# A change to a kernel

A Trainium2 kernel in raw Bass. Each change is traced through the code before it is run; then its result is given, and at the end why.

## The inputs

From the reference program:

~~~python
kernel_name = 'mk_flamingo_gated_d1_seqx_r4_17a505'
~~~

The reference program's inputs, by name, type and shape:

~~~text
x: float32 [8, 112, 256]
ctx_1024: float32 [8, 375, 256]
g_xattn: float32 [1]
g_ffn: float32 [1]
L0_ffn_gate_w: float32 [8, 256]
L0_ffn_gate_b: float32 [8]
L0_ffn_w1: float32 [8, 1024, 256]
L0_ffn_b1: float32 [8, 1024]
L0_ffn_w2: float32 [8, 256, 1024]
L0_ffn_b2: float32 [8, 256]
~~~

## The kernel

This version passes the check below. Parts that the changes do not touch are left out, as marked.

~~~python
from contextlib import ExitStack
import concourse.bass as bass
from concourse import mybir
P = 128
ALU = mybir.AluOpType
ACT = mybir.ActivationFunctionType
AX_X = mybir.AxisListType.X
F32 = mybir.dt.float32
BF16 = mybir.dt.bfloat16
F16 = mybir.dt.float16
I32 = mybir.dt.int32
U32 = mybir.dt.uint32
EPS = 1e-5
B, S, D = 8, 112, 256
CTX = 375
E, H = 8, 1024
TOKENS = B * S
KD, KH = D // P, H // P
CC, CR = 3, CTX // 3
SPARE = P - CR
CT = KD * CC * P
DL = D + 2 * E
CW = CT + CC * DL
ROW = D + 4
MEAN, VAR, RSTD, VEPS, X0 = 0, 1, 2, 3, 4
RAW = X0 + D
SL = S + E
CHUNKS = TOKENS // P
WARM = 10
AHEAD = 4
EARLY = 3
# ... lines 32 to 38 stand in the diff
NOWHERE = 65536.0
def gated_cross_attention_moe(nc, x, x_rest, ctx, small, w1t, w2t, b2, out):
    x2_dram = nc.dram_tensor("x2_rows", (TOKENS, ROW), F32, kind="Internal").ap()
    with ExitStack() as stack:
        def sb(name, shape, dt=F32):
            return stack.enter_context(nc.sbuf_tensor(name, shape, dt))
        def ps(name, shape):
            return stack.enter_context(nc.psum_tensor(name, shape, F32))
        def sem(name):
            return stack.enter_context(nc.semaphore(name))
        w1 = sb("w1", [P, E, KD * H])
        w2 = sb("w2", [P, E, KH * D])
        b2b = sb("b2b", [P, E * D])
        smalls = sb("smalls", [P, SMALL])
        gw, gb = smalls[:, 0:KD * E], smalls[:, KD * E:(KD + 1) * E]
        b1, gates = smalls[:, (KD + 1) * E:SMALL - 2], smalls[:, SMALL - 2:SMALL]
        tg = sb("tg", [P, 2])
        region = sb("region", [P, B * CW])
        cxs = region[:, :].rearrange("p (b n) -> p b n", b=B)
        cxT, cx = cxs[:, :, 0:CT], cxs[:, :, CT:CW]
        hid = region[:, 0:2 * H].rearrange("p (q n) -> p q n", q=2)
        hidT = region[:, 2 * H:4 * H].rearrange("p (q k n) -> p q k n", q=2, k=KH)
# ... lines 61 to 74 stand in the diff
        stats = sb("stats", [P, 6])
        stats2 = sb("stats2", [P, 6])
        mv = sb("mv", [P, B, 5])
# ... lines 78 to 80 left out
        ident = sb("ident", [P, P])
        tri = sb("tri", [P, S], BF16)
        ones = sb("ones", [P, P], BF16)
        iota_r = sb("iota_r", [P, P], BF16)
# ... lines 85 to 91 left out
        idw = sb("idw", [P, B])
        upto = sb("upto", [P, C, C])
        lg = sb("lg", [P, B, E])
        cand = sb("cand", [P, B, E])
        mx = sb("mx", [P, B])
        first = sb("first", [P, B])
# ... lines 98 to 104 stand in the diff
        base = sb("base", [P, B], I32)
        key = sb("key", [P, B])
        pick_r = sb("pick_r", [P, B, P], BF16)
# ... lines 108 to 110 left out
        from_row0 = sb("from_row0", [P, C], U32)
        to_row0 = sb("to_row0", [P, C], U32)
        empty0 = sb("empty0", [P, C])
# ... lines 114 to 117 left out
        flags = sb("flags", [P, C, MAX_OVER])
# ... lines 119 to 121 left out
        before = sb("before", [P, MAX_OVER, C])
        before_n = sb("before_n", [P, MAX_OVER, C])
        ej = sb("ej", [P, MAX_OVER])
        sj = sb("sj", [P, MAX_OVER])
        cj = sb("cj", [P, MAX_OVER])
# ... lines 127 to 144 stand in the diff
        cx_in = [sem(f"cx_in{b}") for b in range(B)]
        w1_in = [sem(f"w1_in{e}") for e in range(E)]
        w2_in = [sem(f"w2_in{e}") for e in range(E)]
        pool_step = sem("pool_step")
        ident_ok, gmean_ok, consts_ok = sem("ident_ok"), sem("gmean_ok"), sem("consts_ok")
        still_ok, gw_sum_ok = sem("still_ok"), sem("gw_sum_ok")
        tg_ok, veps_ok = sem("tg_ok"), sem("veps_ok")
        s1_ok, stats_ok, rstd_ok, xn_ok = sem("s1_ok"), sem("stats_ok"), sem("rstd_ok"), sem("xn_ok")
        xnT_done, xnT_ok = sem("xnT_done"), sem("xnT_ok")
        sc_done, gel_ok = sem("sc_done"), sem("gel_ok")
# ... lines 155 to 167 stand in the diff
        tok0_done, rows0_ok, to_rows0_ok = sem("tok0_done"), sem("rows0_ok"), sem("to_rows0_ok")
        picks_ok, tok_done, tok_read = sem("picks_ok"), sem("tok_done"), sem("tok_read")
        rows_ok, ctrl_ok = sem("rows_ok"), sem("ctrl_ok")
        cnt_read = sem("cnt_read")
        first_in = [sem("first_in0"), sem("first_in1")]
# ... lines 173 to 175 left out
        xgn_ok, xgT_done, xgT_ok = sem("xgn_ok"), sem("xgT_done"), sem("xgT_ok")
        h_done = sem("h_done")
        h0_ok, h1_ok = sem("h0_ok"), sem("h1_ok")
        hT_done = sem("hT_done")
        hTa_ok, hTd_ok = sem("hTa_ok"), sem("hTd_ok")
        y_done, base_ok, o_ok = sem("y_done"), sem("base_ok"), sem("o_ok")
# ... lines 182 to 184 left out
        def _(sp):
# ... lines 186 to 191 left out
            def load_expert(e):
                sp.dma_start(w1[:, e, :], w1t[e]).then_inc(w1_in[e], 16)
                sp.dma_start(w2[:, e, :], w2t[e]).then_inc(w2_in[e], 16)
# ... lines 195 to 202 left out
            sp.dma_start(x2[:, HEAD:B, :], x_rest).then_inc(x_in[3], 16)
# ... lines 204 to 207 left out
                load_context(b)
            load_expert(0)
# ... lines 210 to 222 stand in the diff
            pool.wait_ge(pool_step, 1)
            pool.affine_select(out=ident[:], in_=ident[:], compare_op=ALU.not_equal, fill=1.0, base=0,
                               pattern=[[-1, P]], channel_multiplier=1).then_inc(ident_ok, 1)
            pool.memset(g_mean[:], 1.0 / D).then_inc(gmean_ok, 1)
            pool.memset(power[:], -0.5).then_inc(pool_step, 1)
            pool.memset(eps[:], EPS).then_inc(pool_step, 1)
            pool.wait_ge(pool_step, 3)
# ... lines 230 to 235 left out
            def of_x(b):
                pool.wait_ge(stats_ok, b + 1)
                inverse_std(mv[0:S, b, :]).then_inc(rstd_ok, 1)
            def std_of_x(b):
                pool.wait_ge(rstd_ok, b + 1)
                pool.tensor_tensor(mv[0:S, b, 4:5], mv[0:S, b, 3:4], mv[0:S, b, 2:3], ALU.mult).then_inc(std_ok, 1)
            def of_x2(b):
                pool.wait_ge(stats2_ok, b + 1)
                inverse_std(x2[0:S, b, MEAN:X0]).then_inc(rstd2_ok, 1)
            def pick(b, group):
# ... lines 246 to 258 stand in the diff
            for b in range(2):
# ... lines 260 to 265 stand in the diff
                               pattern=[[1, S]], channel_multiplier=-1).then_inc(consts_ok, 1)
            pool.iota(iota_r[:], [[1, P]], base=0, channel_multiplier=0,
                      allow_small_or_imprecise_dtypes=True).then_inc(consts_ok, 1)
            pool.iota(iota_e[:], [[-1, E]], base=E, channel_multiplier=0,
                      allow_small_or_imprecise_dtypes=True).then_inc(consts_ok, 1)
            pool.iota(iota_c[:], [[-1, C]], base=C, channel_multiplier=0,
                      allow_small_or_imprecise_dtypes=True).then_inc(pool_step, 1)
# ... lines 273 to 280 left out
            pool.iota(idw[:], [[S, B]], base=1, channel_multiplier=1,
                      allow_small_or_imprecise_dtypes=True).then_inc(consts_ok, 1)
            pool.iota(row_1[:], [[0, 1]], base=1, channel_multiplier=1,
                      allow_small_or_imprecise_dtypes=True).then_inc(consts_ok, 1)
            pool.memset(upto[:], 1.0).then_inc(pool_step, 1)
            pool.wait_ge(pool_step, 7)
            pool.memset(iota_c0[:, 0:1], float(E)).then_inc(consts_ok, 1)
            pool.memset(iota_c0[:, 1:2], -1.0).then_inc(consts_ok, 1)
# ... lines 289 to 295 stand in the diff
                of_x2(b)
                if b < 2:
                    of_x(b + 6)
                    std_of_x(b + 6)
# ... lines 300 to 319 stand in the diff
                    bounds_check=TOKENS - 1, oob_is_err=False)
            def scatter(rows, idx):
                return pool.indirect_dma_start(
                    out=out, out_offset=bass.IndirectOffsetOnAxis(ap=idx, axis=0), in_=rows, in_offset=None,
# ... lines 324 to 330 stand in the diff
                gather(xg[:, j, :], from_row0[:, j:j + 1]).then_inc(landed, 16)
            pool.wait_ge(rows_ok, 1)
            pool.wait_ge(ctrl_ok, 1)
            n_over = pool.value_load(ctrl[0:1, 2 * MAX_OVER:2 * MAX_OVER + 1], min_val=0, max_val=MAX_OVER)
# ... lines 335 to 363 left out
        def _(act):
# ... lines 365 to 388 left out
            def gate_share(b):
                scored = sc_ps[b % 2][0:CR, 0:CC * SL].rearrange("p (c n) -> p c n", c=CC)
                act.wait_ge(cx_in[b], 16)
                act.activation(cx[0:CR, b, :].rearrange("p (c n) -> p c n", c=CC)[:, :, D:D + E], scored[:, :, S:SL],
                               ACT.Copy).then_inc(cg_ok, 1)
            def x_share(b):
                act.wait_ge(at_done, b + 1)
                act.wait_ge(std_ok, b + 1)
                act.activation(x2[0:S, b, RAW:ROW + E], at_ps[b % 2][0:S, D + E:DL], ACT.Copy,
                               scale=mv[0:S, b, 4:5]).then_inc(xl_ok, 1)
# ... lines 399 to 415 stand in the diff
            xnT_copy(0)
            xnT_copy(1)
# ... lines 418 to 420 left out
            for b in range(B):
                if b + 1 < B:
                    spare_rows(b + 1)
                if b + 2 < B:
                    xnT_copy(b + 2)
# ... lines 426 to 439 stand in the diff
                for k in pairs:
                    act.wait_ge(hT_done, 4 * j + k + 1)
# ... lines 442 to 450 stand in the diff
                    j = 2 * t + q
                    relu(j, q, j - 1)
                    xgT_copy(j + 1, 1 - q)
            relu(E, 0, E - 1)
            def h0_copy(m, q):
                act.wait_ge(h_done, 2 * m + 1)
                act.activation(hid[:, q, 0:H // 2], h_ps[0][:], ACT.Copy).then_inc(h0_ok, 1)
# ... lines 458 to 475 left out
        def _(dve):
# ... lines 477 to 483 left out
            def norm_x(b):
                dve.wait_ge(rstd_ok, b + 1)
                dve.tensor_scalar(xn[0:S, b, :], x2[0:S, b, X0:RAW], mv[0:S, b, 0:1], mv[0:S, b, 2:3],
                                  ALU.subtract, ALU.mult).then_inc(xn_ok, 1)
            def centre_gates(q):
                dve.wait_ge(gm_done, 1)
                dve.tensor_tensor(xnT[:, q, :].rearrange("p (k n) -> p k n", k=KD)[:, :, S:SL],
# ... lines 491 to 510 stand in the diff
                    dve.wait_ge(stats2_ok, b)
                dve.bn_stats(stats2[0:S, :], x2[0:S, b, X0:RAW]).then_inc(s2_ok, 1)
            def join_x2(b):
                dve.wait_ge(s2_ok, b + 1)
                dve.bn_aggr(x2[0:S, b, MEAN:MEAN + 2], stats2[0:S, :]).then_inc(stats2_ok, 1)
            def residual(b):
                add_attention(b)
                stats_x2(b)
# ... lines 519 to 530 stand in the diff
            def largest(b, n, group):
                dve.wait_ge(lg_ok, b + n)
                dve.tensor_reduce(mx[0:S, b:b + n], lg[0:S, b:b + n], AX_X, ALU.max).then_inc(mx_ok, 1)
            def candidates(b, n, group):
                dve.wait_ge(mx_ok, group)
                for c in range(b, b + n):
                    dve.scalar_tensor_tensor(out=cand[0:S, c, :], in0=lg[0:S, c, :], scalar=mx[0:S, c:c + 1],
                                             in1=iota_e[0:S, :], op0=ALU.is_equal, op1=ALU.mult).then_inc(cand_ok, 1)
            def first_one(b, n, group):
                dve.wait_ge(cand_ok, b + n)
                dve.tensor_reduce(first[0:S, b:b + n], cand[0:S, b:b + n], AX_X, ALU.max).then_inc(first_ok, 1)
            def one_hot(b, n, group):
                dve.wait_ge(first_ok, group)
                classes = iota_c0 if b < EARLY else iota_c
# ... lines 545 to 553 stand in the diff
                largest(b, n, group)
# ... lines 555 to 578 stand in the diff
            stats_x(0)
            dve.wait_ge(small_in, 16)
            dve.tensor_tensor(gw_sum[:], gw[:, 0:E], gw[:, E:KD * E], ALU.add).then_inc(gw_sum_ok, 1)
# ... lines 582 to 591 left out
            stats_x(5)
            norm_x(4)
# ... lines 594 to 631 stand in the diff
            dve.wait_ge(empty0_ok, 1)
            dve.scalar_tensor_tensor(out=to_row0[:], in0=tok0_ps[:, 0:C], scalar=-1.0, in1=empty0[:], op0=ALU.add,
                                     op1=ALU.add).then_inc(to_rows0_ok, 1)
            steps = [0]
            def step(instruction):
                instruction.then_inc(dve_step, 1)
                steps[0] += 1
# ... lines 639 to 648 stand in the diff
                step(dve.tensor_tensor(before[:], over_upto[:].unsqueeze(1).to_broadcast([P, MAX_OVER, C]),
                                       iota_j[:].unsqueeze(2).to_broadcast([P, MAX_OVER, C]), ALU.is_le))
                step(dve.tensor_reduce(ej[:], before[:], AX_X, ALU.add))
                step(dve.tensor_tensor(before_n[:], before[:], over[:].unsqueeze(1).to_broadcast([P, MAX_OVER, C]),
                                       ALU.mult))
# ... lines 654 to 687 left out
            def norm_block(j, q, rows, later=True):
                if later:
                    dve.wait_ge(xgT_done, j - 1)
                dve.tensor_scalar(xgn[:, q, :], rows[:, X0:ROW], rows[:, MEAN:MEAN + 1], rows[:, RSTD:RSTD + 1],
                                  ALU.subtract, ALU.mult).then_inc(xgn_ok, 1)
            def relu_pair(j, q, e, k):
                dve.wait_ge(hT_done, 4 * j + k + 1)
                for r in range(2):
                    dve.tensor_scalar(hidT[:, q, 2 * k + r, :], hT_ps[k][:, r * P:(r + 1) * P],
                                      b1[:, bass.ds(e * KH + 2 * k + r, 1)], 0.0, ALU.add,
                                      ALU.max).then_inc(hTd_ok, 1)
            def relu(j, q, e):
# ... lines 700 to 725 stand in the diff
            with dve.Fori(0, E // 2 - 2) as t:
                for r in range(2):
                    j = 2 * t + r + 1
                    relu(j + 1, r, j)
# ... lines 730 to 781 left out
        def _(pe):
            def turn_xn(b):
# ... lines 784 to 786 left out
                for k in range(KD):
                    mm = pe.transpose(xnT_ps[:, k * S:(k + 1) * S], xn[0:S, b, k * P:(k + 1) * P], ident[0:S, 0:S])
                mm.then_inc(xnT_done, 1)
            def scores(b):
# ... lines 791 to 794 left out
                for c in range(CC):
                    for k in range(KD):
                        mm = pe.matmul(sc_ps[b % 2][:, c * SL:(c + 1) * SL],
# ... lines 798 to 800 left out
            def attend(b):
# ... lines 802 to 805 left out
                for c in range(CC):
                    mm = pe.matmul(at_ps[b % 2][0:S, 0:DL], gel[:, b % 2, c * S:(c + 1) * S],
# ... lines 808 to 810 left out
            def same_batch(b, n, **flags):
                return pe.matmul(ranks(b)[0:S, b * C:(b + n) * C], tri[0:S, :], flat[:, b * C:(b + n) * C], **flags)
            def running(b, n, **flags):
                pe.wait_ge(cum_ok, b + n - 1)
                return pe.matmul(ranks(b)[0:S, b * C:(b + n) * C], ones[0:S, 0:S],
                                 cum[0:S].rearrange("p b e -> p (b e)")[:, b * C:(b + n) * C], **flags)
# ... lines 817 to 850 stand in the diff
                    if part % 2 == 1:
                        mm.then_inc(hT_done, 1)
            def down(j, q, e, parts=range(KH), y=y_ps):
                for part in parts:
                    pe.wait_ge((hTa_ok, hTd_ok)[part // 2 % 2], 4 * j + part // 4 * 2 + part % 2 + 1)
                    mm = pe.matmul(y[:, 0:D], hidT[:, q, part, :], w2[:, e, part * D:(part + 1) * D],
                                   start=(part == 0), stop=(part == KH - 1))
                if part == KH - 1:
                    mm.then_inc(y_done, 1)
# ... lines 860 to 873 left out
            keep_warm(2)
            pe.wait_ge(gwc_ok, 2)
# ... lines 876 to 933 stand in the diff
                down(j, j % 2, j - 1)
            def up_over(m, q, e, later=True):
                pe.wait_ge(xgT_ok, BLOCKS + m + 1)
                for n, read in enumerate((h0_ok, h1_ok)):
                    if later:
                        pe.wait_ge(read, m)
                    for k in range(KD):
                        mm = pe.matmul(h_ps[n][:], xgT[:, q, k * P:(k + 1) * P],
# ... lines 942 to 944 left out
            def turn_hidden(m, q):
# ... lines 946 to 949 left out
                for k in range(KH // 2):
                    for r in range(2):
                        mm = pe.transpose(hT_ps[k][:, r * P:(r + 1) * P],
# ... lines 953 to 1029 left out
~~~

## The check

Each version is built for the chip and then run in the instruction-level simulator with its race detector on. The run must end, and the outputs must be finite and agree with the reference within bounds. A version can fail by a data race, a semaphore race, a deadlock, NaN or inf, wrong values, a read of memory that it has not written, or a refusal by the build. The simulator fills memory that was never written with NaN and refuses most reads of bytes that still belong to an earlier tile.

## Change 1, to the kernel above

~~~diff
--- before.py
+++ after.py
@@ -32,7 +32,8 @@
 HEAD = 3
 C = E + 1
 BLOCKS = C
-MAX_OVER = CHUNKS - 1
+MAX_OVER = CHUNKS
+SMALL_BLOCK = 64
 SLOTS = MAX_OVER * C
 SMALL = KD * E + E + E * KH + 2
 LEAST = -3.4e38
@@ -61,14 +62,16 @@
         xg = region[:, 4 * H:4 * H + (BLOCKS + 2) * ROW].rearrange("p (j n) -> p j n", j=BLOCKS + 2)
         xgn = region[:, 7 * H:7 * H + 2 * D].rearrange("p (q n) -> p q n", q=2)
         xgT = region[:, 7 * H + 2 * D:7 * H + 4 * D].rearrange("p (q n) -> p q n", q=2)
-        xn2 = w2[:, E - 1, 0:EARLY * D].rearrange("p (b n) -> p b n", b=EARLY)
         gel = w1[:, E - 1, 0:2 * CC * S].rearrange("p (q n) -> p q n", q=2)
-        pick_x = w1[:, E - 1, H:H + EARLY * P].rearrange("p (b n) -> p b n", b=EARLY)
+        yT = w1[:, E - 1, 2 * CC * S:2 * CC * S + KD * SMALL_BLOCK]
+        pick_s = w1[:, E - 1, H:H + EARLY * SMALL_BLOCK].rearrange("p (b n) -> p b n", b=EARLY)
+        pick_x = w1[:, E - 1, H + EARLY * SMALL_BLOCK:H + EARLY * SMALL_BLOCK + (B - EARLY) * P]
+        pick_x = pick_x.rearrange("p (b n) -> p b n", b=B - EARLY)
         xn = w1[:, E - 2, 0:B * D].rearrange("p (b n) -> p b n", b=B)
+        xn2 = xn
         x2 = sb("x2", [P, B, ROW + E])
         xnT = w2[:, E - 1, H:H + 2 * KD * SL].rearrange("p (q n) -> p q n", q=2)
-        g_mean = sb("g_mean", [P, P])
-        still = sb("still", [P, P])
+        g_mean, still = w2[:, E - 1, 0:P], w2[:, E - 1, P:2 * P]
         gw_sum = sb("gw_sum", [P, E])
         pick_r0 = sb("pick_r0", [P, B, P], F16)
         pick_e0 = sb("pick_e0", [P, B, C], F16)
@@ -98,7 +101,10 @@
         oh = sb("oh", [P, B, C], BF16)
         rk = sb("rk", [P, B, C])
         rank = sb("rank", [P, B])
-        is_e0 = sb("is_e0", [P, EARLY])
+        is_e0 = sb("is_e0", [P, B])
+        far = sb("far", [P, EARLY])
+        cnt = sb("cnt", [P, C])
+        cnt_add = sb("cnt_add", [P, C])
         cum = sb("cum", [P, B, C], BF16)
         rank_i = sb("rank_i", [P, B], I32)
         rmod = sb("rmod", [P, B])
@@ -127,18 +133,21 @@
         ctrl = sb("ctrl", [P, 2 * MAX_OVER + 1], I32)
         banks = [ps(f"bank{i}", [P, 512]) for i in range(8)]
         xnT_ps, rk_ps = banks[0], banks[7]
-        xg0_ps = [banks[2], banks[0]]
+        xs_ps = banks[2]
+        x1_ps = [banks[0], banks[4]]
+        hTs_ps = banks[5]
         at_ps = banks[3:5]
         gm_ps = banks[7]
         sc_ps = [banks[1], banks[5]]
-        tok0_ps, tok_ps = banks[0], banks[1]
+        tok0_ps, tok_ps = banks[7], banks[1]
         cnt_ps = tok_ps[:, 2 * SLOTS:2 * SLOTS + C]
         h_ps = banks[0:2]
         hT_ps = banks[2:6]
         y_ps, xgT_ps = banks[6], banks[7]
+        yT_ps, ys_ps = banks[6], banks[0]
         y_over_ps = banks[7]
         def ranks(b):
-            return {3: banks[6], 6: banks[1], B - 1: banks[6]}.get(b, rk_ps)
+            return {EARLY: banks[6], 6: banks[1]}.get(b, rk_ps)
         x_in = [sem("x_in0"), sem("x_in1"), sem("x_in2"), sem("x_in3")]
         small_in, b2_in = sem("small_in"), [sem("b2_in0"), sem("b2_in1")]
         cxT_in = [sem("cxT_in0"), sem("cxT_in1"), sem("cxT_in2")]
@@ -155,13 +164,15 @@
         at_done, x2_ok = sem("at_done"), sem("x2_ok")
         s2_ok, stats2_ok, rstd2_ok, xn2_ok = sem("s2_ok"), sem("stats2_ok"), sem("rstd2_ok"), sem("xn2_ok")
         gm_done, gwc_ok = sem("gm_done"), sem("gwc_ok")
-        cg_ok, xl_ok, spare_ok, last_l_ok = sem("cg_ok"), sem("xl_ok"), sem("spare_ok"), sem("last_l_ok")
+        cg_ok, xl_ok, spare_ok = sem("cg_ok"), sem("xl_ok"), sem("spare_ok")
         x2_stored = sem("x2_stored")
         dve_step = sem("dve_step")
         lg_ok, mx_ok, cand_ok = sem("lg_ok"), sem("mx_ok"), sem("cand_ok")
         first_ok, oh_ok, is_e0_ok, empty0_ok = sem("first_ok"), sem("oh_ok"), sem("is_e0_ok"), sem("empty0_ok")
         rk_done, rank_read, rank_ok = sem("rk_done"), sem("rank_read"), sem("rank_ok")
-        pick_x_ok, picks0_ok, placed = sem("pick_x_ok"), sem("picks0_ok"), sem("placed")
+        pick_s_ok, picks0_ok, placed = sem("pick_s_ok"), sem("picks0_ok"), sem("placed")
+        pick_mid_ok, pick_end_ok, yT_done, yT_ok = sem("pick_mid_ok"), sem("pick_end_ok"), sem("yT_done"), sem("yT_ok")
+        rank0_ok, far_ok, cnt_ok = sem("rank0_ok"), sem("far_ok"), sem("cnt_ok")
         pick_last_ok, place_last_ok, cnt_done = sem("pick_last_ok"), sem("place_last_ok"), sem("cnt_done")
         cum_ok = sem("cum_ok")
         std_ok, half_done, half_ok = sem("std_ok"), sem("half_done"), sem("half_ok")
@@ -210,13 +221,14 @@
             sp.dma_start(b2b[:, 0:D], b2[0:D].partition_broadcast(P)).then_inc(b2_in[0], 16)
             load_expert(1)
             sp.wait_ge(xnT_done, B)
-            sp.wait_ge(xgT_done, 1)
-            sp.wait_ge(first_in[1], 16)
+            sp.wait_ge(xgT_done, 2)
             sp.wait_ge(xg_in[0], 16)
             load_expert(2)
             sp.dma_start(b2b[:, D:E * D], b2[D:E * D].partition_broadcast(P)).then_inc(b2_in[1], 16)
-            for e in range(3, E):
+            for e in range(3, E - 1):
                 load_expert(e)
+            sp.wait_ge(y_done, 1)
+            load_expert(E - 1)
         @block.gpsimd
         def _(pool):
             pool.memset(ident[:], 0.0).then_inc(pool_step, 1)
@@ -246,13 +258,18 @@
                 pool.wait_ge(rank_ok, group)
                 pool.tensor_scalar(pick_r0[0:S, b, :], iota_r[0:S, :], rank[0:S, b:b + 1], None,
                                    ALU.is_equal).then_inc(picks0_ok, 1)
+            def pick_expert_0(b):
+                pool.wait_ge(rank_ok, 2)
+                pool.wait_ge(is_e0_ok, 3)
+                pool.tensor_scalar(pick_x[0:S, b - EARLY, :], iota_r[0:S, :], rank[0:S, b:b + 1], is_e0[0:S, b:b + 1],
+                                   ALU.is_equal, ALU.mult).then_inc(pick_mid_ok, 1)
             def place():
-                n = B - 1
-                pool.wait_ge(oh_ok, 5)
+                n = B - 2
+                pool.wait_ge(oh_ok, 3)
                 pool.tensor_tensor(pick_e0[0:S, 0:n, :], oh[0:S, 0:n, :],
                                    idw[0:S, 0:n].unsqueeze(2).to_broadcast([S, n, C]), ALU.mult).then_inc(placed, 1)
             def running_count(b):
-                pool.wait_ge(oh_ok, max(1, b - 2))
+                pool.wait_ge(oh_ok, 1 if b <= EARLY else 2 if b == EARLY + 1 else 3)
                 if b >= 2:
                     pool.wait_ge(cum_ok, b - 1)
                 pool.tensor_tensor(cum[0:S, b, :], cum[0:S, b - 1, :], oh[0:S, b - 1, :], ALU.add).then_inc(cum_ok, 1)
@@ -260,6 +277,8 @@
                 of_x(b)
             for b in range(2):
                 std_of_x(b)
+            of_x(2)
+            std_of_x(2)
             pool.memset(ones[:], 1.0).then_inc(pool_step, 1)
             pool.wait_ge(pool_step, 4)
             pool.affine_select(out=tri[:], in_=ones[:, 0:S], compare_op=ALU.is_gt, fill=0.0, base=0,
@@ -289,7 +308,10 @@
             pool.affine_select(out=upto[:], in_=upto[:], compare_op=ALU.is_ge, fill=0.0, base=0,
                                pattern=[[1, C], [-1, C]], channel_multiplier=0).then_inc(consts_ok, 1)
             pool.memset(cum[:, 0, :], 0.0).then_inc(consts_ok, 1)
-            for b in range(2, 6):
+            pool.memset(cnt_add[:], 0.0).then_inc(pool_step, 1)
+            pool.wait_ge(pool_step, 8)
+            pool.memset(cnt_add[:, 0:1], float(P - SMALL_BLOCK)).then_inc(consts_ok, 1)
+            for b in range(3, 6):
                 of_x(b)
                 std_of_x(b)
             for b in range(4):
@@ -300,20 +322,20 @@
             for b in range(1, EARLY + 1):
                 running_count(b)
             of_x2(4)
+            pick(0, 1)
+            pick(1, 1)
             running_count(4)
-            pick(0, 1)
+            pick(2, 1)
             of_x2(5)
-            pick(1, 1)
-            pick(2, 1)
             running_count(5)
             running_count(6)
+            place()
             of_x2(6)
             of_x2(7)
-            pick(3, 2)
-            pick(4, 2)
-            running_count(7)
-            place()
-            pick(5, 3)
+            for b in range(EARLY, 6):
+                pick_expert_0(b)
+            for b in range(EARLY, 6):
+                pick(b, 2)
             def gather(to, idx):
                 return pool.indirect_dma_start(
                     out=to, out_offset=None, in_=x2_dram, in_offset=bass.IndirectOffsetOnAxis(ap=idx, axis=0),
@@ -324,7 +346,7 @@
                     bounds_check=TOKENS - 1, oob_is_err=False)
             pool.wait_ge(x2_stored, 16 * B)
             pool.wait_ge(rows0_ok, 1)
-            for j in (1, 2, 0, *range(3, BLOCKS)):
+            for j in (2, 0, 1, *range(3, BLOCKS)):
                 if j >= 4:
                     pool.wait_ge(xg_in[j % 2], 16 * (j // 2 - 1))
                 landed = first_in[j] if j < 2 else xg_in[j % 2]
@@ -399,17 +421,28 @@
             def store_x2(b):
                 act.wait_ge(rstd2_ok, b + 1)
                 act.dma_start(x2_dram[b * S:(b + 1) * S, :], x2[0:S, b, 0:ROW]).then_inc(x2_stored, 16)
-            def expert_0():
+            def pick_early():
                 act.wait_ge(is_e0_ok, 1)
                 for b in range(EARLY):
                     act.wait_ge(picks0_ok, b + 1)
-                    act.activation(pick_x[0:S, b, :], pick_r0[0:S, b, :], ACT.Copy,
-                                   scale=is_e0[0:S, b:b + 1]).then_inc(pick_x_ok, 1)
+                    act.activation(pick_s[0:S, b, :], pick_r0[0:S, b, 0:SMALL_BLOCK], ACT.Copy,
+                                   scale=is_e0[0:S, b:b + 1]).then_inc(pick_s_ok, 1)
+            def small_copy():
+                act.wait_ge(xgT_done, 1)
+                act.activation(xgT[:, 0, 0:KD * SMALL_BLOCK], xs_ps[:, 0:KD * SMALL_BLOCK], ACT.Copy).then_inc(xgT_ok, 1)
+            def small_relu(k):
+                act.wait_ge(hT_done, k + 1)
+                for part in (2 * k, 2 * k + 1):
+                    act.activation(hidT[:, 0, part, 0:SMALL_BLOCK], hTs_ps[:, part * SMALL_BLOCK:(part + 1) * SMALL_BLOCK],
+                                   ACT.Relu, bias=b1[:, part:part + 1]).then_inc((hTa_ok, hTd_ok)[k % 2], 1)
+            def yT_copy():
+                act.wait_ge(yT_done, 1)
+                act.activation(yT, yT_ps[:, 0:KD * SMALL_BLOCK], ACT.Copy).then_inc(yT_ok, 1)
             def first_halves():
                 act.wait_ge(half_done, 1)
-                act.activation(xgT[:, 0, 0:P], xg0_ps[0][:, 0:P], ACT.Copy).then_inc(half_ok, 1)
-                act.wait_ge(xgT_done, 1)
-                act.activation(xgT[:, 0, P:2 * P], xg0_ps[1][:, 0:P], ACT.Copy).then_inc(xgT_ok, 1)
+                act.activation(xgT[:, 1, 0:P], x1_ps[0][:, 0:P], ACT.Copy).then_inc(half_ok, 1)
+                act.wait_ge(xgT_done, 2)
+                act.activation(xgT[:, 1, P:2 * P], x1_ps[1][:, 0:P], ACT.Copy).then_inc(xgT_ok, 1)
             def xgT_copy(j, q, turned=xgT_ps):
                 act.wait_ge(xgT_done, j + 1)
                 act.activation(xgT[:, q, :], turned[:, 0:D], ACT.Copy).then_inc(xgT_ok, 1)
@@ -426,14 +459,19 @@
                 if b + 1 < B:
                     gelu(b + 1)
                     gate_share(b + 1)
-                    x_share(b)
                 if b == B - 2:
-                    expert_0()
+                    pick_early()
+                x_share(b)
                 if b >= 1:
                     store_x2(b - 1)
-                if b == B - 1:
-                    first_halves()
+            small_copy()
+            small_relu(0)
+            small_relu(1)
             store_x2(B - 1)
+            small_relu(2)
+            small_relu(3)
+            yT_copy()
+            first_halves()
             def relu(j, q, e, later=True, pairs=(0, 2)):
                 if later:
                     act.wait_ge(y_done, j - 1)
@@ -442,9 +480,7 @@
                     for r in range(2):
                         act.activation(hidT[:, q, 2 * k + r, :], hT_ps[k][:, r * P:(r + 1) * P], ACT.Relu,
                                        bias=b1[:, bass.ds(e * KH + 2 * k + r, 1)]).then_inc((hTa_ok, hTd_ok)[k % 2], 1)
-            relu(0, 0, 0, later=False, pairs=range(4))
-            xgT_copy(1, 1)
-            relu(1, 1, 0, later=False)
+            relu(1, 1, 0, later=False, pairs=range(4))
             xgT_copy(2, 0)
             with act.Fori(1, E // 2) as t:
                 for q in range(2):
@@ -491,20 +527,10 @@
                                   gw.rearrange("p (k e) -> p k e", k=KD),
                                   gm_ps[:, 0:E].unsqueeze(1).to_broadcast([P, KD, E]), ALU.subtract).then_inc(gwc_ok, 1)
             def add_attention(b):
-                n = D + E if b < B - 1 else D
                 dve.wait_ge(at_done, b + 1)
-                if b < B - 1:
-                    dve.wait_ge(xl_ok, b + 1)
-                dve.scalar_tensor_tensor(out=x2[0:S, b, X0:X0 + n], in0=at_ps[b % 2][0:S, 0:n], scalar=tg[0:S, 0:1],
-                                         in1=x2[0:S, b, X0:X0 + n], op0=ALU.mult, op1=ALU.add).then_inc(x2_ok, 1)
-            def add_last_logits():
-                b = B - 1
-                dve.wait_ge(std_ok, B)
-                dve.tensor_scalar(x2[0:S, b, RAW:ROW + E], at_ps[b % 2][0:S, D + E:DL], mv[0:S, b, 4:5], None,
-                                  ALU.mult).then_inc(xl_ok, 1)
-                dve.wait_ge(xl_ok, B)
-                dve.scalar_tensor_tensor(out=x2[0:S, b, RAW:ROW + E], in0=at_ps[b % 2][0:S, D:D + E], scalar=tg[0:S, 0:1],
-                                         in1=x2[0:S, b, RAW:ROW + E], op0=ALU.mult, op1=ALU.add).then_inc(last_l_ok, 1)
+                dve.wait_ge(xl_ok, b + 1)
+                dve.scalar_tensor_tensor(out=x2[0:S, b, X0:ROW + E], in0=at_ps[b % 2][0:S, 0:D + E], scalar=tg[0:S, 0:1],
+                                         in1=x2[0:S, b, X0:ROW + E], op0=ALU.mult, op1=ALU.add).then_inc(x2_ok, 1)
             def stats_x2(b):
                 dve.wait_ge(x2_ok, b + 1)
                 if b >= 1:
@@ -519,12 +545,11 @@
                 join_x2(b)
             def norm_x2(b):
                 dve.wait_ge(rstd2_ok, b + 1)
+                dve.wait_ge(xnT_done, b + 1)
                 dve.tensor_scalar(xn2[0:S, b, :], x2[0:S, b, X0:RAW], x2[0:S, b, MEAN:MEAN + 1],
                                   x2[0:S, b, RSTD:RSTD + 1], ALU.subtract, ALU.mult).then_inc(xn2_ok, 1)
             def logits(b, n):
                 dve.wait_ge(rstd2_ok, b + n)
-                if b + n == B:
-                    dve.wait_ge(last_l_ok, 1)
                 for c in range(b, b + n):
                     dve.scalar_tensor_tensor(out=lg[0:S, c, :], in0=x2[0:S, c, RAW:ROW + E], scalar=x2[0:S, c, RSTD:RSTD + 1],
                                              in1=gb[0:S, :], op0=ALU.mult, op1=ALU.add).then_inc(lg_ok, 1)
@@ -545,9 +570,9 @@
                 dve.tensor_tensor(oh[0:S, b:b + n], classes[0:S, :].unsqueeze(1).to_broadcast([S, n, C]),
                                   first[0:S, b:b + n].unsqueeze(2).to_broadcast([S, n, C]),
                                   ALU.is_equal).then_inc(oh_ok, 1)
-            def is_expert_0():
-                dve.wait_ge(first_ok, 1)
-                dve.tensor_scalar(is_e0[0:S, :], first[0:S, 0:EARLY], float(E), None,
+            def is_expert_0(b, n, group):
+                dve.wait_ge(first_ok, group)
+                dve.tensor_scalar(is_e0[0:S, b:b + n], first[0:S, b:b + n], float(E), None,
                                   ALU.is_equal).then_inc(is_e0_ok, 1)
             def route(b, n, group):
                 logits(b, n)
@@ -555,24 +580,33 @@
                 candidates(b, n, group)
                 first_one(b, n, group)
                 one_hot(b, n, group)
+                is_expert_0(b, n, group)
             def own_count(b, n, group):
                 dve.wait_ge(rk_done, group)
                 dve.tensor_tensor(rk[0:S, b:b + n], ranks(b)[0:S, b * C:(b + n) * C].rearrange("p (b e) -> p b e", b=n),
                                   oh[0:S, b:b + n], ALU.mult).then_inc(rank_read, 1)
-            def rank_of(b, n, group):
+            def rank_of(b, n, group, signal):
                 dve.wait_ge(rank_read, group)
-                dve.tensor_reduce(rank[0:S, b:b + n], rk[0:S, b:b + n], AX_X, ALU.add).then_inc(rank_ok, 1)
-            def rank_one(b, group):
-                dve.wait_ge(rk_done, group)
-                dve.wait_ge(rank_ok, group - 1)
-                dve.tensor_tensor_reduce(out=rk[0:S, b, :], in0=ranks(b)[0:S, b * C:(b + 1) * C], in1=oh[0:S, b, :],
-                                         scale=1.0, scalar=0.0, op0=ALU.mult, op1=ALU.add,
-                                         accum_out=rank[0:S, b:b + 1]).then_inc(rank_ok, 1)
-            def place(b):
-                dve.wait_ge(oh_ok, 6)
-                dve.tensor_scalar(pick_e0[0:S, b, :], oh[0:S, b, :], idw[0:S, b:b + 1], None, ALU.mult).then_inc(place_last_ok, 1)
-            def pick(b, group):
-                dve.wait_ge(rank_ok, group)
+                return dve.tensor_reduce(rank[0:S, b:b + n], rk[0:S, b:b + n], AX_X, ALU.add).then_inc(signal, 1)
+            def move_far():
+                dve.wait_ge(rank0_ok, 1)
+                dve.wait_ge(is_e0_ok, 1)
+                dve.scalar_tensor_tensor(out=far[0:S, :], in0=rank[0:S, 0:EARLY], scalar=float(SMALL_BLOCK),
+                                         in1=is_e0[0:S, 0:EARLY], op0=ALU.is_ge, op1=ALU.mult).then_inc(far_ok, 1)
+                dve.wait_ge(far_ok, 1)
+                dve.scalar_tensor_tensor(out=rank[0:S, 0:EARLY], in0=far[0:S, :], scalar=float(P - SMALL_BLOCK),
+                                         in1=rank[0:S, 0:EARLY], op0=ALU.mult, op1=ALU.add).then_inc(rank_ok, 1)
+            def pick_expert_0(b):
+                dve.wait_ge(rank_ok, 3)
+                dve.wait_ge(is_e0_ok, 4)
+                dve.tensor_scalar(pick_x[0:S, b - EARLY, :], iota_r[0:S, :], rank[0:S, b:b + 1], is_e0[0:S, b:b + 1],
+                                  ALU.is_equal, ALU.mult).then_inc(pick_end_ok, 1)
+            def place(b, n):
+                dve.wait_ge(oh_ok, 4)
+                dve.tensor_tensor(pick_e0[0:S, b:b + n, :], oh[0:S, b:b + n, :],
+                                  idw[0:S, b:b + n].unsqueeze(2).to_broadcast([S, n, C]),
+                                  ALU.mult).then_inc(place_last_ok, 1)
+            def pick(b):
                 dve.tensor_scalar(pick_r0[0:S, b, :], iota_r[0:S, :], rank[0:S, b:b + 1], None,
                                   ALU.is_equal).then_inc(pick_last_ok, 1)
             dve.memset(still[:], 0.0).then_inc(still_ok, 1)
@@ -594,38 +628,37 @@
             dve.wait_ge(tg_ok, 1)
             for b in range(B):
                 if b == 6:
-                    route(5, 1, 4)
+                    route(4, 2, 3)
                 add_attention(b)
                 stats_x2(b)
                 join_x2(b)
-                if 1 <= b <= EARLY:
+                if 1 <= b <= 5:
                     norm_x2(b - 1)
                 if b < 2:
                     stats_x(b + 6)
                 if b < 3:
                     norm_x(b + 5)
-                if b == 3:
-                    dve.wait_ge(consts_ok, 12)
+                if b == 2:
+                    dve.wait_ge(consts_ok, 13)
                     route(0, 3, 1)
-                    is_expert_0()
                 if b == 4:
+                    own_count(0, 3, 1)
+                    rank_of(0, 3, 1, rank0_ok)
+                    move_far()
                     route(3, 1, 2)
-                    own_count(0, 3, 1)
-                    rank_of(0, 3, 1)
-                if b == 5:
-                    route(4, 1, 3)
-                if b == 6:
-                    own_count(3, 2, 2)
-                    rank_of(3, 2, 2)
-            add_last_logits()
-            route(6, 1, 5)
-            rank_one(5, 3)
-            route(7, 1, 6)
-            place(7)
-            rank_one(6, 4)
-            rank_one(7, 5)
-            pick(7, 5)
-            pick(6, 4)
+            norm_x2(5)
+            own_count(3, 3, 2)
+            rank_of(3, 3, 2, rank_ok)
+            norm_x2(6)
+            route(6, 2, 4)
+            norm_x2(7)
+            own_count(6, 2, 3)
+            rank_of(6, 2, 3, rank_ok)
+            for b in (6, 7):
+                pick_expert_0(b)
+            for b in (6, 7):
+                pick(b)
+            place(6, 2)
             dve.wait_ge(tok0_done, 1)
             dve.tensor_scalar(from_row0[:], tok0_ps[:, 0:C], -1.0, 0.0, ALU.add, ALU.max).then_inc(rows0_ok, 1)
             dve.tensor_scalar(empty0[:], tok0_ps[:, 0:C], 0.0, NOWHERE, ALU.is_equal, ALU.mult).then_inc(empty0_ok, 1)
@@ -639,10 +672,12 @@
                 dve.wait_ge(dve_step, steps[0])
             def over_control():
                 dve.wait_ge(cnt_done, 1)
+                dve.tensor_tensor(cnt[:], cnt_ps, cnt_add[:], ALU.add).then_inc(cnt_read, 1)
+                dve.wait_ge(cnt_read, 1)
                 for c in range(MAX_OVER):
-                    last = dve.tensor_scalar(flags[:, :, c], cnt_ps, float(P * (c + 1)), None, ALU.is_gt)
-                last.then_inc(cnt_read, 1)
-                dve.wait_ge(cnt_read, 1)
+                    last = dve.tensor_scalar(flags[:, :, c], cnt[:], float(P * (c + 1)), None, ALU.is_gt)
+                last.then_inc(cnt_ok, 1)
+                dve.wait_ge(cnt_ok, 1)
                 step(dve.tensor_reduce(over[:], flags[:], AX_X, ALU.add))
                 step(dve.tensor_tensor(cum2[:], upto[:], over[:].unsqueeze(1).to_broadcast([P, C, C]), ALU.mult))
                 step(dve.tensor_reduce(over_upto[:], cum2[:], AX_X, ALU.add))
@@ -700,26 +735,23 @@
                 dve.wait_ge(y_done, j - 1)
                 for k in (1, 3):
                     relu_pair(j, q, e, k)
-            def bias_2(e, rows):
-                dve.scalar_tensor_tensor(out=rows[:, X0:ROW], in0=b2b[:, bass.ds(e * D, D)], scalar=tg[:, 1:2],
+            def bias_2(e, rows, n=P):
+                dve.scalar_tensor_tensor(out=rows[:, X0:ROW], in0=b2b[0:n, bass.ds(e * D, D)], scalar=tg[0:n, 1:2],
                                          in1=rows[:, X0:ROW], op0=ALU.mult, op1=ALU.add).then_inc(base_ok, 1)
-            def finish(j, rows, y=y_ps):
+            def finish(j, rows, y=y_ps, n=P):
                 dve.wait_ge(base_ok, j + 1)
                 dve.wait_ge(y_done, j + 1)
-                dve.scalar_tensor_tensor(out=rows[:, X0:ROW], in0=y[:, 0:D], scalar=tg[:, 1:2], in1=rows[:, X0:ROW],
+                dve.scalar_tensor_tensor(out=rows[:, X0:ROW], in0=y[0:n, 0:D], scalar=tg[0:n, 1:2], in1=rows[:, X0:ROW],
                                          op0=ALU.mult, op1=ALU.add).then_inc(o_ok, 1)
             over_control()
-            dve.wait_ge(first_in[1], 16)
-            norm_block(1, 1, xg[:, 1, :], later=False)
             dve.wait_ge(xg_in[0], 16)
             norm_block(2, 0, xg[:, 2, :], later=False)
             over_picks()
-            for k in (1, 3):
-                relu_pair(1, 1, 0, k)
             dve.wait_ge(first_in[0], 16)
             dve.wait_ge(b2_in[0], 16)
-            bias_2(0, xg[:, 0, :])
-            finish(0, xg[:, 0, :])
+            bias_2(0, xg[0:SMALL_BLOCK, 0, :], SMALL_BLOCK)
+            finish(0, xg[0:SMALL_BLOCK, 0, :], ys_ps, SMALL_BLOCK)
+            dve.wait_ge(first_in[1], 16)
             dve.wait_ge(xg_in[1], 16)
             norm_block(3, 1, xg[:, 3, :])
             over_table()
@@ -817,34 +849,69 @@
             def rank_sums(b, n):
                 running(b, n, start=True, stop=False)
                 same_batch(b, n, start=False, stop=True).then_inc(rk_done, 1)
-            def first_half(k):
-                for b in range(EARLY):
-                    pe.wait_ge(pick_x_ok, b + 1)
-                    mm = pe.matmul(xg0_ps[k][:, 0:P], xn2[0:S, b, k * P:(k + 1) * P], pick_x[0:S, b, :],
-                                   start=(b == 0), stop=(b == EARLY - 1))
-                return mm
+            def gather_small():
+                for k in range(KD):
+                    for b in range(EARLY):
+                        pe.wait_ge(pick_s_ok, b + 1)
+                        pe.wait_ge(xn2_ok, b + 1)
+                        mm = pe.matmul(xs_ps[:, k * SMALL_BLOCK:(k + 1) * SMALL_BLOCK], xn2[0:S, b, k * P:(k + 1) * P],
+                                       pick_s[0:S, b, :], start=(b == 0), stop=(b == EARLY - 1))
+                mm.then_inc(xgT_done, 1)
+            def gather_first(b):
+                pe.wait_ge(xn2_ok, b + 1)
+                for k in range(KD):
+                    mm = pe.matmul(x1_ps[k][:, 0:P], xn2[0:S, b, k * P:(k + 1) * P], pick_x[0:S, b - EARLY, :],
+                                   start=(b == EARLY), stop=(b == B - 1))
+                    if b == B - 1:
+                        mm.then_inc((half_done, xgT_done)[k], 1)
+            def up_small():
+                pe.wait_ge(xgT_ok, 1)
+                pe.wait_ge(w1_in[0], 16)
+                for part in range(KH):
+                    for n in range(KD):
+                        mm = pe.matmul(hTs_ps[:, part * SMALL_BLOCK:(part + 1) * SMALL_BLOCK],
+                                       w1[:, 0, n * H + part * P:n * H + (part + 1) * P],
+                                       xgT[:, 0, n * SMALL_BLOCK:(n + 1) * SMALL_BLOCK], start=(n == 0), stop=(n == KD - 1))
+                    if part % 2 == 1:
+                        mm.then_inc(hT_done, 1)
+            def down_small(k):
+                for part in range(KH):
+                    if k == 0:
+                        pe.wait_ge((hTa_ok, hTd_ok)[part // 2 % 2], part // 4 * 2 + part % 2 + 1)
+                    mm = pe.matmul(yT_ps[:, k * SMALL_BLOCK:(k + 1) * SMALL_BLOCK],
+                                   w2[:, 0, part * D + k * P:part * D + (k + 1) * P], hidT[:, 0, part, 0:SMALL_BLOCK],
+                                   start=(part == 0), stop=(part == KH - 1))
+                if k == KD - 1:
+                    mm.then_inc(yT_done, 1)
+            def turn_small():
+                pe.wait_ge(yT_ok, 1)
+                pe.wait_ge(half_ok, 1)
+                for k in range(KD):
+                    mm = pe.transpose(ys_ps[0:SMALL_BLOCK, k * P:(k + 1) * P],
+                                      yT[:, k * SMALL_BLOCK:(k + 1) * SMALL_BLOCK], ident[:])
+                mm.then_inc(y_done, 1)
             def tokens(b):
                 return pe.matmul(tok0_ps[:, 0:C], pick_r0[0:S, b, :], pick_e0[0:S, b, :],
-                                 start=(b == 0), stop=(b == 6))
+                                 start=(b == 0), stop=(b == B - 1))
             def turn_block(j, q):
-                pe.wait_ge(xgn_ok, j)
+                pe.wait_ge(xgn_ok, j - 1)
                 for k in range(KD):
                     mm = pe.transpose(xgT_ps[:, k * P:(k + 1) * P], xgn[:, q, k * P:(k + 1) * P], ident[:])
                 mm.then_inc(xgT_done, 1)
             def up(j, parts=range(KH)):
-                e = max(j - 1, 0)
-                if j:
+                e = j - 1
+                if j == 1:
+                    pe.wait_ge(half_ok, 1)
+                else:
                     pe.wait_ge(xgT_ok, j + 1)
-                else:
-                    pe.wait_ge(half_ok, 1)
                 pe.wait_ge(w1_in[e], 16)
                 for part in parts:
                     k = part // 2
-                    if part % 2 == 0 and j >= 1:
+                    if part % 2 == 0:
                         pe.wait_ge((hTa_ok, hTd_ok)[k % 2], 4 * (j - 1) + k // 2 * 2 + 2)
                     for n in range(KD):
-                        if j == 0 and n == 1:
-                            pe.wait_ge(xgT_ok, 1)
+                        if j == 1 and n == 1:
+                            pe.wait_ge(xgT_ok, 2)
                         mm = pe.matmul(hT_ps[k][:, part % 2 * P:(part % 2 + 1) * P],
                                        w1[:, e, n * H + part * P:n * H + (part + 1) * P],
                                        xgT[:, j % 2, n * P:(n + 1) * P], start=(n == 0), stop=(n == KD - 1))
@@ -876,58 +943,70 @@
             for b in range(B):
                 if b + 1 < B:
                     scores(b + 1)
-                if b == 5:
-                    pe.wait_ge(consts_ok, 12)
-                    rank_sums(0, 3)
                 if b + 2 < B:
                     turn_xn(b + 2)
                 attend(b)
-                if b == 6:
-                    pe.wait_ge(oh_ok, 3)
-                    rank_sums(3, 2)
-            first_half(0).then_inc(half_done, 1)
-            first_half(1).then_inc(xgT_done, 1)
+                if b == 4:
+                    pe.wait_ge(consts_ok, 13)
+                    pe.wait_ge(oh_ok, 1)
+                    rank_sums(0, 3)
+            gather_small()
+            pe.wait_ge(oh_ok, 3)
+            rank_sums(3, 3)
+            up_small()
+            pe.wait_ge(pick_mid_ok, 1)
+            pe.wait_ge(x2_ok, B)
+            gather_first(3)
+            pe.wait_ge(rank_read, 2)
+            pe.wait_ge(w2_in[0], 16)
+            down_small(0)
+            pe.wait_ge(cum_ok, 6)
             pe.wait_ge(oh_ok, 4)
+            of_6, of_7 = ranks(6)[0:S, 6 * C:7 * C], ranks(6)[0:S, 7 * C:8 * C]
+            pe.matmul(of_6, ones[0:S, 0:S], cum[0:S, 6, :], start=True, stop=False)
+            pe.matmul(of_6, tri[0:S, :], oh[0:S, 6, :], start=False, stop=True)
+            pe.matmul(of_7, ones[0:S, 0:S], cum[0:S, 6, :], start=True, stop=False)
+            pe.matmul(of_7, ones[0:S, 0:S], oh[0:S, 6, :], start=False, stop=False)
+            pe.matmul(of_7, tri[0:S, :], oh[0:S, 7, :], start=False, stop=True).then_inc(rk_done, 1)
+            down_small(1)
+            pe.wait_ge(pick_mid_ok, 2)
+            gather_first(4)
+            pe.wait_ge(pick_mid_ok, 3)
+            gather_first(5)
+            pe.wait_ge(pick_end_ok, 1)
+            gather_first(6)
+            pe.wait_ge(pick_end_ok, 2)
+            gather_first(7)
             pe.wait_ge(rank_read, 1)
-            rank_sums(5, 1)
-            up(0, (0, 1))
-            pe.wait_ge(oh_ok, 5)
-            rank_sums(6, 1)
-            up(0, (2, 3))
-            pe.wait_ge(rank_read, 2)
-            running(B - 1, 1, start=True, stop=False)
-            pe.wait_ge(oh_ok, 6)
-            same_batch(B - 1, 1, start=False, stop=True).then_inc(rk_done, 1)
-            up(0, (4,))
             pe.wait_ge(placed, 1)
             for b in range(6):
                 pe.wait_ge(picks0_ok, b + 1)
                 tokens(b)
             pe.wait_ge(place_last_ok, 1)
-            for b in (7, 6):
-                pe.wait_ge(pick_last_ok, 8 - b)
+            for b in (6, 7):
+                pe.wait_ge(pick_last_ok, b - 5)
                 mm = tokens(b)
             mm.then_inc(tok0_done, 1)
-            pe.matmul(cnt_ps, ones[0:S, :], cum[0:S, B - 1, :], start=True, stop=False)
-            pe.matmul(cnt_ps, ones[0:S, :], oh[0:S, B - 1, :], start=False, stop=True).then_inc(cnt_done, 1)
-            up(0, range(5, KH))
-            pe.wait_ge(w2_in[0], 16)
-            down(0, 0, 0, range(0, KH - 2))
-            turn_block(1, 1)
-            down(0, 0, 0, range(KH - 2, KH))
-            up(1, range(0, KH - 2))
+            pe.wait_ge(rank_read, 3)
+            pe.matmul(cnt_ps, ones[0:S, :], cum[0:S, 6, :], start=True, stop=False)
+            pe.matmul(cnt_ps, ones[0:S, :], oh[0:S, 6, :], start=False, stop=False)
+            pe.matmul(cnt_ps, ones[0:S, :], oh[0:S, 7, :], start=False, stop=True).then_inc(cnt_done, 1)
+            up(1)
+            turn_small()
+            down(1, 1, 0, range(0, KH - 2))
             turn_block(2, 0)
-            up(1, range(KH - 2, KH))
+            down(1, 1, 0, range(KH - 2, KH))
             up(2, range(0, KH // 2))
             pe.wait_ge(picks_ok, 1)
             for b in range(B):
                 mm = pe.matmul(tok_ps[:, 0:2 * SLOTS], pick_r[0:S, b, :], pick_k[0:S, b, :],
                                start=(b == 0), stop=(b == B - 1))
             mm.then_inc(tok_done, 1)
-            up(2, range(KH // 2, KH))
-            for j in range(1, E - 1):
-                if j >= 2:
-                    up(j + 1)
+            up(2, range(KH // 2, KH - 2))
+            turn_block(3, 1)
+            up(2, range(KH - 2, KH))
+            for j in range(2, E - 1):
+                up(j + 1)
                 turn_block(j + 2, j % 2)
                 pe.wait_ge(w2_in[j - 1], 16)
                 pe.wait_ge(o_ok, j)
~~~

### Trace

1. The hunks, in order.
 - Constants: `MAX_OVER` becomes `CHUNKS` = 7; `SMALL_BLOCK` = 64.
 - Aliases: `yT`, `pick_s`, `pick_x` in `w1[:, 7]`; `xn2 = xn` in `w1[:, 6]`; `g_mean`, `still` in `w2[:, 7]`.
 - New tiles `far`, `cnt`, `cnt_add`; wider `is_e0`.
 - PSUM: `xs_ps` bank 2, `x1_ps` banks 0 and 4, `hTs_ps` bank 5, `tok0_ps` bank 7, `yT_ps` bank 6, `ys_ps` bank 0, `ranks` in 7, 6, 1.
 - Semaphores renamed and added.
 - SP: later load of expert 7.
 - Pool: `pick_expert_0`, `place` over 6 batches, new order, `cnt_add`.
 - ACT: `pick_early`, `small_copy`, `small_relu`, `yT_copy`, `first_halves` on slot 1.
 - DVE: one path for all logits, groups (0,3), (3,1), (4,2), (6,2), `move_far`, `cnt`, 64-row `finish`.
 - PE: `gather_small`, `gather_first`, `up_small`, `down_small`, `turn_small`, reordered tail.

2. Aliases. A row of `w1[:, 7]` has KD*H = 2048 columns. `gel` is 0..671, `yT` 672..799, `pick_s` 1024..1215, `pick_x` 1216..1855: disjoint. In `w2[:, 7]`, `g_mean` and `still` end at 256 and `xnT` starts at 1024. Does the load of expert 7 overwrite them early? `sp.wait_ge(y_done, 1)` follows `turn_small`, which PE issues after every `gather_first`, `attend` and `down_small`; matmuls complete in program order. `xn2` sits in expert 6, and its load waits `xgT_done` 2, set by the last `gather_first(7)`. Closed.

3. `xn2 = xn`. Can `norm_x2(b)` overwrite `xn[b]` before its transpose reads it? `dve.wait_ge(xnT_done, b + 1)` is set by `turn_xn(b)`'s last transpose. PE issues `turn_xn(b+2)` before `attend(b)`, so DVE at b=1, wanting 1, and after the loop, wanting 8, both get through. Closed.

4. Pool and DVE counts. `pool_step` goes to 8 with the `cnt_add` memset, and `consts_ok` 13 is the former 12 plus one.
 DVE at b=2 runs `route(0,3,1)`, needing `rstd2_ok` 3; Pool's `of_x2(2)` needs `stats2_ok` 3, already given by `join_x2(2)`. At b=4 `own_count` needs `rk_done` 1; PE gives it after `attend(4)`, needing `oh_ok` 1 and `cum_ok` 2. At b=6 `route(4,2,3)` needs `rstd2_ok` 6, and Pool reaches `of_x2(5)` after picks that need only `rank_ok` 1.
 `running_count(4)` reads `oh[3]` and waits `oh_ok` 2; 5 and 6 wait 3. ACT's `pick_early` at b=6 needs `picks0_ok` 3, which Pool's first three picks give. No cycle.

5. Tail. PE's `gather_first(3)` needs `pick_mid_ok` 1, which needs `rank_ok` 2 from `rank_of(3,3,2)`, which needs `rk_done` 2 from `rank_sums(3,3)`, issued earlier. `rk_done` 3 needs `oh_ok` 4 and `cum_ok` 6. `gather_first(6)` needs `pick_end_ok` 1, which needs `rank_ok` 3. All are produced upstream. No deadlock.

6. Values. Expert-0 tokens of batches 0..2 with rank 64 or more move by P-64 = 64 to rank 128 or more, beyond block 0, and `cnt_add` adds the same 64 to class 0. Later expert-0 tokens are class 1, ranked by 128-column `pick_x`. Counts and ranks agree. `cnt_ps` is columns 126..134 of bank 1.

7. `x1_ps` accumulation stays open across other matmuls. Does another start flag clear it? Between `gather_first(3)` and `(7)` PE writes banks 6 and 1; the open groups are in banks 0 and 4. The Trainium skill's PSUM page limits a `first_mm` clear to its own bank and written quadrants. Closed. Bank 4's earlier reader, `add_attention(7)`, is ordered by `pe.wait_ge(x2_ok, B)`.

8. Mixed increments on `hTd_ok`. ACT adds 2 in each of `small_relu(1)` and `(3)`, then 4 in `relu(1, ...)`; DVE begins at j=2. DVE's first wait is `hT_done` 4*2+1+1 = 10, which PE gives in `up(2)`, after `down(1, ...)` waited for `hTd_ok` 8. The increments are ordered.

9. Bank 5 in the small block. `up_small` writes all eight parts of 64 columns to `hTs_ps`: 8*64 = 512 columns, exactly one bank. After each odd part: `mm.then_inc(hT_done, 1)`. PE then goes straight to the next pair, with no wait inside the loop. ACT does `act.wait_ge(hT_done, k + 1)` and reads parts 2k and 2k+1 from the same bank.
 Trip by trip: at `hT_done` = 1 `small_relu(0)` may read columns 0..127 while PE writes columns 128..511 with 12 further matmuls. At 2, `small_relu(1)` may read 128..255 while 8 matmuls remain. At 3, 4 remain. Only `small_relu(3)`, after `hT_done` 4, is behind every write.
 Does an earlier wait hold ACT back? `small_copy` precedes it and itself feeds `xgT_ok` 1, on which `up_small` starts; `small_relu(0)` then waits only for `hT_done` 1. Does a later wait hold PE? Its next wait, `pick_mid_ok`, comes after the loop.

10. Are disjoint columns enough? The PSUM page says no: TensorE writing and ScalarE reading one bank in the same 32-partition quadrant at once raise `PSUM_COLLISION`, even at different columns. Both operands span all 128 partitions, so every quadrant is shared. In the ordinary path `hT_ps[k]` gives each pair its own bank, and `hT_done` frees a bank PE has left; the small block loses that separation. The bank's start flags do no harm to finished sums; the fault is the simultaneous access.

11. Remaining shared banks. Bank 6: `rank_read` 2 precedes `down_small`, and `yT_done` follows both halves. Bank 7: `rank_read` 1 precedes `tokens`. Bank 1: `rank_read` 3 precedes `cnt_ps`. Bank 2: `xgT_done` 1 follows both halves of `gather_small`. Bank 0: `half_ok` precedes `turn_small`. In `up(1)`, `xgT_ok` 2 precedes the bank-4 writes and `hTd_ok` 4 precedes bank 5. These close.

12. Operand checks. Pool's `pick_expert_0` uses only SBUF, with two fp32 pointer scalars. `finish(0)` uses `y[0:n]`, `tg[0:n]` and 64-row `xg`, matching `ys_ps[0:SMALL_BLOCK]`. Each DVE instruction takes one PSUM tensor. No refusal appears.

13. Weighing. Semaphore counts, aliases and values hold where printed. The one fault is bank 5: `up_small` keeps writing the bank whose first columns `small_relu(0..2)` read, with nothing ordering them. The window covers a dozen matmuls and opens right at the signal, so overlap is expected in any run. Nothing earlier stops the run, so the forecast is a PSUM bank conflict reported as a data race; the remaining doubt is whether the detector counts disjoint columns of a bank.

Verdict before the run: it fails with a data race (chance of passing: 32 in 100).

### Result

The version failed with a data race.

~~~text
PsumBankConflict: PSUM bank conflict (core 0): Activation READ(bank5) and the earlier PE WRITE(bank5) both use PSUM bank 5, partitions 0-31, and nothing orders them: the earlier instruction is PE instruction #126 and engine Activation is only synchronized with PE instructions through #116.
Prior Instruction I-2214 :  PE Matmult out=[dt.float32@bank5_set+384:[[512, 128], [1, 64]]] in=[dt.float32@region_set+7744:[[12672, 128], [1, 64]], dt.float32@w1_set+1792:[[16384, 128], [1, 128]]] start_tensor_calc=False stop_tensor_calc=True tile_size=(128, 128) tile_position=(0, 0) 
Current Instruction I-701 : ACT Activation wait:S[hT_done]>=1 out=[dt.float32@region_set+2048:[[12672, 128], [1, 64]]] in=[dt.float32@bank5_set:[[512, 128], [1, 64]], dt.float32@smalls_set+24:[[90, 128], [1, 1]], 1, 0] func=ActivationFunctionType.Relu  update:S[hTa_ok]++1
~~~

## Trying a fix

Steps 9 and 10 found it: PE #126 is a later `up_small` matmul into bank 5 at column 384, and I-701 is `small_relu(0)` behind `hT_done` 1, ordered only through PE #116. Every small read must follow the fourth `hT_done`, after the last bank-5 write.

~~~diff
--- before.py
+++ after.py
@@ -432,5 +432,5 @@
                 act.activation(xgT[:, 0, 0:KD * SMALL_BLOCK], xs_ps[:, 0:KD * SMALL_BLOCK], ACT.Copy).then_inc(xgT_ok, 1)
             def small_relu(k):
-                act.wait_ge(hT_done, k + 1)
+                act.wait_ge(hT_done, KH // 2)
                 for part in (2 * k, 2 * k + 1):
                     act.activation(hidT[:, 0, part, 0:SMALL_BLOCK], hTs_ps[:, part * SMALL_BLOCK:(part + 1) * SMALL_BLOCK],
~~~

`KH // 2` is 4, and `up_small` gives its fourth increment on its last matmul, with no wait on ACT inside its loop, so no new cycle arises. The next bank-5 writes, in `up(1)`, wait for `hTd_ok` 4. The semaphore totals are unchanged. The remaining risk is a later fault that this conflict hid, in the reordered tail or in lines left out; the printed bank handovers and counts close. Chance of passing: 77 in 100.

The patched version passed the check.

The pass bears out the cause and the handover: the patch cures the fault, though the patched version was not run on a chip. With one bank, and no wait for ACT inside the loop of `up_small`, waiting for all four `hT_done` increments adds no needless order. It gives up the overlap of `small_relu(0)` to `small_relu(2)` with the rest of `up_small`. The try's "must" holds only while `up_small` writes one bank without waiting for ACT. Earlier reads would also be ordered if PE waited for each read before its next pair, or if each pair had its own bank, as `hT_ps[k]` in `up`.

## Why change 1 failed

The rule: two engines on one PSUM bank and quadrant must be ordered, whatever the columns. The Trainium skill's PSUM page measures a TensorE write against a ScalarE read raising `PSUM_COLLISION`, disjoint columns included, so on a chip an overlap could raise that error and return wrong data. Before the change, `up(0)` wrote `hT_ps[k]`, one bank per pair, so `hT_done` handed over a bank PE had left.

The trace in hindsight. Steps 9 and 10 decided it, and the first run agrees with both.

Step 12 is false in "Each DVE instruction takes one PSUM tensor": at most one is right, since `move_far` and `bias_2` read none.

The doubt in step 13, "whether the detector counts disjoint columns of a bank", is settled: it does. The failing version stopped at the conflict; the patched version ran past it, and no further race, deadlock or wrong value showed.

To carry over. When a change packs several results into one PSUM bank and signals after each part, check that each write to that bank in the quadrants it reads is either covered by the reader's wait or made to wait for the read, whatever the columns.
